# A change to a kernel

A Trainium2 kernel in raw Bass. Each change is traced through the code before it is run; then its result is given, and at the end why.

## The inputs

From the reference program:

~~~python
kernel_name = 'mk_flamingo_gated_d2_seqx_r8_1cd242'
~~~

The reference program's inputs, by name, type and shape:

~~~text
x: float32 [32, 128, 128]
ctx_1024: float32 [32, 77, 128]
g_xattn: float32 [2]
g_ffn: float32 [2]
L0_xattn_wq: float32 [128, 1024]
L0_xattn_wk: float32 [128, 1024]
L0_xattn_wv: float32 [128, 1024]
L0_xattn_wo: float32 [1024, 128]
L0_xattn_bo: float32 [128]
L0_xattn_w1: float32 [128, 512]
L0_xattn_b1: float32 [512]
L0_xattn_w2: float32 [512, 128]
L0_xattn_b2: float32 [128]
L0_xattn_ln1_g: float32 [128]
L0_xattn_ln1_b: float32 [128]
L0_xattn_ln2_g: float32 [128]
L0_xattn_ln2_b: float32 [128]
L0_ffn_gate_w: float32 [64, 128]
L0_ffn_gate_bias: float32 [64]
L0_ffn_Wg: float32 [64, 88, 128]
L0_ffn_Wu: float32 [64, 88, 128]
L0_ffn_Wd: float32 [64, 128, 88]
L0_ffn_Sg: float32 [176, 128]
L0_ffn_Su: float32 [176, 128]
L0_ffn_Sd: float32 [128, 176]
L1_xattn_Wq: float32 [32, 128]
L1_xattn_bq: float32 [32]
L1_xattn_Wk: float32 [32, 128]
L1_xattn_bk: float32 [32]
L1_xattn_Wv: float32 [128, 128]
L1_xattn_bv: float32 [128]
L1_ffn_scale: float32 [128]
L1_ffn_gate_w: float32 [16, 128]
L1_ffn_gate_b: float32 [16]
L1_ffn_mlp1_w: float32 [16, 256, 128]
L1_ffn_mlp1_b: float32 [16, 256]
L1_ffn_mlp2_w: float32 [16, 128, 128]
L1_ffn_mlp2_b: float32 [16, 128]
~~~

## The kernel

This version passes the check below. Parts that the changes do not touch are left out, as marked.

~~~python
import math
from contextlib import ExitStack
import numpy as np
import concourse.bass as bass
from concourse import mybir
F32 = mybir.dt.float32
BF16 = mybir.dt.bfloat16
I32 = mybir.dt.int32
U32 = mybir.dt.uint32
ALU = mybir.AluOpType
ACT = mybir.ActivationFunctionType
AX_X = mybir.AxisListType.X
P = 128
D = 128
B = 32
NC_CTX = 77
# ... lines 17 to 20 left out
E1, K1 = 16, 4
QK = 32
EPS = 1e-5
CHUNKS = 2
TC = B // CHUNKS
G = 4
GC = TC // G
SLOTS = TC * P * TOPK // P + E
SS = SLOTS // G
BIG = 65536.0
GONE = -1e30
LIMIT, ALPHA = 7.0, 1.702
V_LN1G, V_LN1B, V_LN2G, V_LN2B, V_B1, V_SCALE, V_BM1 = 0, 1, 2, 3, 4, 8, 9
V_BQ, V_BK, V_GATES, V_END = 25, 26, 27, 31
R_LN1G, R_LN1B, R_BO, R_B2, R_BV, R_GBIAS, R_GB1, R_END = 0, 128, 256, 384, 512, 640, 704, 720
C_ID, C_UP, C_STEP, C_SLOT, C_HOT = 0, 128, 256, 272, 274
# ... lines 37 to 39 left out
    def done(self, ins):
        ins.then_inc(self.sem, 1)
        self.k += 1
    def wait(self):
        self.eng.wait_ge(self.sem, self.base + self.k)
    def step(self, ins):
        self.done(ins)
        self.wait()
# ... lines 48 to 54 left out
def build(nc, a):
    one = lambda i: bass.ds(i, 1)
    ctx = ExitStack()
    with ctx:
        def sb(name, shape, dt=F32):
            return ctx.enter_context(nc.sbuf_tensor("sb_" + name, shape, dt))
        def sem(name):
            return ctx.enter_context(nc.semaphore(name))
        X = sb("X", [P, B, D])
        Yf = sb("Y", [P, B * D])
        Y = Yf[:, :].rearrange("p (b d) -> p b d", b=B)
        XR = sb("XR", [P, TC, D])
        WGU = sb("WGU", [P, E, 1 + 2 * EI])
        RW_ = sb("RW", [P, E * D])
        WD = RW_[0:EI, :].rearrange("p (e d) -> p e d", e=E)
# ... lines 70 to 72 left out
        AW = sb("AW", [P, 4096])
        WQ, WK = AW[:, 0:1024], AW[:, 1024:2048]
        WH = AW[:, 2048:4096].rearrange("p (h d) -> p h d", h=H)
        A1 = sb("A1", [P, 7 * 1024])
# ... lines 77 to 79 left out
        VEC = sb("VEC", [P, V_END])
        ROWS = sb("ROWS", [P, R_END])
        CON = sb("CON", [P, C_HOT])
# ... lines 83 to 88 left out
        SELB = sb("SELB", [P, TC, E], BF16)
        CSB = sb("CSB", [P, TC, E], BF16)
# ... lines 91 to 93 left out
        ZT = sb("ZT", [P, G * D])
        BS = sb("BS", [P, TC, 6])
        ST = sb("ST", [P, 7, TC])
# ... lines 97 to 104 left out
        PS = ctx.enter_context(nc.psum_tensor("PS", [P, 8, 512], F32))
        ID = CON[:, C_ID:C_ID + P]
# ... lines 107 to 117 left out
        RS, RC, RA, RB, RK = (RT5[:, 1024 * i:1024 * (i + 1)] for i in range(5))
# ... lines 119 to 123 left out
        EHT = [A1[0:EI, 4608 + 512 * i:5120 + 512 * i] for i in range(2)]
        YB = [A1[:, 5632 + 512 * i:6144 + 512 * i].rearrange("p (t n) -> p t n", t=G) for i in range(2)]
        W1E = RT5[:, 0:2048].rearrange("p (e n) -> p e n", e=E1)
        W2E = RT5[:, 2048:4096].rearrange("p (e n) -> p e n", e=E1)
        LW = RT5[:, 4096:5120]
        WQT, WKT, WVT1, GW1 = LW[:, 0:32], LW[:, 32:64], LW[:, 64:192], LW[:, 192:208]
        B2E = LW[0:E1, 208:336]
        RBC = RW_[:, :].rearrange("p (e n) -> p e n", e=E1)
        GBUF = [Yf[:, 1024 * i:1024 * (i + 1)] for i in range(4)]
        CG = AW[0:NC_CTX, 0:512].rearrange("p (t n) -> p t n", t=G)
        CT = AW[:, 512:512 + G * NC_CTX]
        KP = AW[0:QK, 1024:1024 + G * NC_CTX]
# ... lines 136 to 144 stand in the diff
        LB = WGU[:, :, :].rearrange("p e n -> p (e n)")
        TT, ZB = LB[:, 0:2048], LB[:, 2048:4096]
        RTF = LB[0:E1, 4096:6144]
        GL, GO = (LB[:, 7168 + 320 * i:7488 + 320 * i].rearrange("p (t e) -> p t e", t=TC) for i in range(2))
# ... lines 149 to 154 stand in the diff
        te_d = nc.dram_tensor("slot_experts", [CHUNKS, SLOTS], I32).ap()
        ld_c, ld_w, ld_m, ld_r, ld_wgu, ld_wd, ld_l = (sem(n) for n in (
# ... lines 157 to 176 left out
        e_t, e_te, e_gu, e_si, e_h, e_ht, e_hte, e_y, e_ye = (sem("ex_" + n) for n in (
            "xT", "xT_out", "gu", "silu", "h", "hT", "hT_out", "y", "y_out"))
        e_st = [sem(f"ex_store{i}") for i in range(2)]
        l_g = [sem(f"l2_gather{i}") for i in range(4)]
        l_red, l_cg, l_fin, l_out = sem("l2_reduced"), sem("l2_ctx"), sem("l2_final"), sem("l2_stored")
        l_cap, l_rt = sem("l2_cap"), sem("l2_routing_dram")
        l_rb = [sem(f"l2_routing{i}") for i in range(4)]
        n_k, n_aff, n_xa = sem("l2f_k"), sem("l2r_scale"), sem("l2r_scaled")
        l_h, l_hm, l_sg, l_sx, l_y = (sem("l2_" + n) for n in ("h", "hmin", "glu", "weighted", "y"))
        n_z, n_t, n_te, n_q, n_qe, n_ct, n_cte, n_kv, n_kpe, n_vpe, n_s, n_se, n_sh, n_o = (sem("l2f_" + n) for n in (
            "z", "zT", "zT_out", "q", "q_out", "ctxT", "ctxT_out", "kv", "k_out", "v_out", "scores", "tanh",
            "sigmoid", "o"))
        n_x, n_z2, n_t2, n_t2e, n_g, n_d, n_de, n_r, n_rt, n_rte, n_acce, n_f = (sem("l2r_" + n) for n in (
            "x", "z", "zT", "zT_out", "gate", "diff", "silu", "weights", "wT", "wT_out", "sum_out", "sumT"))
        block = ctx.enter_context(nc.Block())
        def bank(n, k=1, p0=0, p1=P):
            return PS[p0:p1, n:n + k, :].rearrange("p a n -> p (a n)")
# ... lines 194 to 200 left out
        ZBANK, LBANK = (0, 6), (7, 5)
        NGR = B // G
        NIT = NGR * E1
        def t3(x, n=G):
            return x.rearrange("p (t e) -> p t e", t=n)
        def spare(p):
            return 4 + (p + 1) % 2
        def cols(x, g):
            return x[:, g % GC * 512:(g % GC + 1) * 512]
        def tiles(g):
            return slice(g * G, (g + 1) * G)
        def slots(g):
# ... lines 213 to 228 stand in the diff
                nc.scalar.activation(KP, bank(7, 1, 0, QK)[:, 0:G * NC_CTX], ACT.Identity,
# ... lines 230 to 236 stand in the diff
                for t in range(G):
                    i = g % GC * G + t
                    ins = nc.scalar.activation(X[:, g * G + t, :], X[:, g * G + t, :], ACT.Identity,
                                               scale=ST[:, 3, one(i)], bias=ST[:, 4, one(i)])
                ins.then_inc(n_xa, 1)
            def sums(f):
                act.wait_ge(l_y, f * E1 + (E1 + 2))
# ... lines 244 to 258 stand in the diff
                    act.wait_ge(l_sg, j)
                nc.scalar.activation(HM[j % 4], bank(j % 4), ACT.Relu, scale=-1.0,
                                     bias=CAP[:, j % E1:j % E1 + 1]).then_inc(l_hm, 1)
            def unit(j):
                act.wait_ge(l_hm, j + 3)
# ... lines 264 to 304 stand in the diff
            def z(a):
# ... lines 306 to 312 left out
            def values(a):
                dve.wait_ge(n_kv, a + 1)
                v.tensor_tensor(VP, t3(bank(7, 1, 0, NC_CTX)),
                                ROWS[0:NC_CTX, R_BV:R_BV + D].unsqueeze(1).to_broadcast([NC_CTX, G, D]),
                                ALU.add).then_inc(n_vpe, 1)
            def sigmoid(a):
                dve.wait_ge(n_se, a + 1)
                v.tensor_scalar(ZS, ZS, 0.5, 0.5, ALU.mult, ALU.add).then_inc(n_sh, 1)
            def x(a):
                dve.wait_ge(n_o, a + 1)
                v.scalar_tensor_tensor(X[:, tiles(a), :], t3(bank(7)), TG[:, 2:3], X[:, tiles(a), :], ALU.mult,
                                       ALU.add).then_inc(n_x, 1)
                dve.wait_ge(n_x, a + 1)
                bn(X, BS, ([a % GC * G + t for t in range(G)], [a * G + t for t in range(G)]))
# ... lines 327 to 333 stand in the diff
                t1, t2, m, s = ST[:, 3, slots(a)], ST[:, 4, slots(a)], mean[:, slots(a)], rstd[:, slots(a)]
                S.step(v.tensor_scalar(t1, s, TG[:, 3:4], None, ALU.mult))
                S.step(v.scalar_tensor_tensor(t2, t1, -1.0, m, ALU.mult, ALU.mult))
# ... lines 337 to 344 stand in the diff
                S.step(ins)
# ... lines 346 to 363 stand in the diff
            def last(f):
                dve.wait_ge(n_f, f + 1)
                dve.wait_ge(n_xa, f + 1)
                v.scalar_tensor_tensor(X[:, tiles(f), :], t3(bank(spare(f + 1))), TG[:, 3:4], X[:, tiles(f), :], ALU.mult,
                                       ALU.add).then_inc(l_fin, 1)
            def weighted(k):
                dve.wait_ge(l_sg, k + 3)
                if k % 4 == 0:
# ... lines 372 to 449 stand in the diff
            def v(a):
                pe.wait_ge(n_kpe, a + 1)
                for t in range(G):
                    ins = mm(PS[0:NC_CTX, 7, t * D:(t + 1) * D], CT[:, t * NC_CTX:(t + 1) * NC_CTX], WVT1,
                             start=True, stop=True)
# ... lines 455 to 462 stand in the diff
                pe.wait_ge(n_sh, a + 1)
                pe.wait_ge(n_vpe, a + 1)
# ... lines 465 to 467 left out
            def zT(r, p):
                pe.wait_ge(n_z2, r + 1)
# ... lines 470 to 488 stand in the diff
                pe.wait_ge(n_t2e, min(p + 2, NGR))
                for t in range(G):
                    ins = nc.tensor.transpose(PS[:, spare(p), t * P:(t + 1) * P], AT[:, t * P:(t + 1) * P], ID)
                ins.then_inc(n_f, 1)
# ... lines 493 to 544 stand in the diff
            sp.dma_start(CTX[:, 0:G, :], a["ctx"][:, 0:G, :]).then_inc(ld_first, 16)
            for dst, name in ((CON, "con"), (VEC, "vec")):
                sp.dma_start(dst[:], a[name]).then_inc(ld_c, 16)
# ... lines 548 to 564 left out
            for c in range(CHUNKS):
                z = ZERO.unsqueeze(1).to_broadcast([P, SLOTS, D])
                sp.dma_start(xs[c].rearrange("(s p) n -> p s n", p=P), z).then_inc(zeroed, 16)
# ... lines 568 to 573 stand in the diff
                o = c * SS
# ... lines 575 to 578 left out
                def store(i, r):
                    sp.wait_ge(e_ye, o + i + 1)
# ... lines 581 to 586 stand in the diff
                    load(i, i)
                def four(q):
# ... lines 589 to 592 left out
                for q in range(SS // 4 - 1):
                    four(q)
                    if c == 0:
                        if q == 2:
                            sp.wait_ge(t_rw, CHUNKS)
                            for dst, name in ((WQT, "wqT1"), (WKT, "wkT1"), (WVT1, "wvT1"), (GW1, "gw1"), (B2E, "b2e")):
                                sp.dma_start(dst, a[name]).then_inc(ld_l, 16)
                        if q >= 3:
# ... lines 601 to 627 stand in the diff
        @block.gpsimd
        def _(pool):
# ... lines 630 to 671 left out
            for c in range(CHUNKS):
                gather(c)
# ... lines 674 to 679 stand in the diff
                act.wait_ge(wh_mm, i + 1)
                nc.scalar.activation(AW[:, 2048 + 512 * i:2560 + 512 * i], bank(1 + i), ACT.Copy).then_inc(wh_ok, 1)
            def attention(c):
                lo, hi = chunk_tiles(c)
                def qk_in(b):
# ... lines 685 to 687 left out
                    nc.scalar.activation(KNT, PS[:, 0, P:P + NC_CTX], ACT.Identity,
                                         bias=VEC[:, V_LN1B:V_LN1B + 1],
                                         scale=VEC[:, V_LN1G:V_LN1G + 1]).then_inc(a_qk, 1)
# ... lines 691 to 748 left out
                def scores(i):
                    act.wait_ge(r_l, lo + i + 1)
                    nc.scalar.activation(RS[:, 256 * i:256 * (i + 1)], bank(LBANK[i % 2])[:, 0:G * E],
                                         ACT.Sigmoid).then_inc(t_s, 1)
# ... lines 753 to 793 left out
            def experts(c):
# ... lines 795 to 802 left out
                def hT_out(i, u):
                    act.wait_ge(e_ht, o + i + 2)
                    nc.scalar.activation(EHT[u], bank(5, 1, 0, EI), ACT.Copy).then_inc(e_hte, 1)
                def y_out(i, u, first=False):
# ... lines 807 to 813 stand in the diff
                x_out(1)
# ... lines 815 to 817 left out
                def body(i, r, first=False):
                    x_out(i + 2)
                    silu(i + 1, (r + 1) % 2)
                    hT_out(i, r % 2)
# ... lines 822 to 834 stand in the diff
                hT_out(SS - 1, 1)
                y_out(SS - 2, 0)
                y_out(SS - 1, 1)
            for c in range(CHUNKS):
                attention(c)
                mlp(c)
# ... lines 841 to 847 stand in the diff
            S = Steps(dstep, dve)
# ... lines 849 to 890 left out
            def tile_stats(tiles, rms=False, part=None):
                S.wait()
                norms(BS[:, tiles, :], mean[:, tiles], ST[:, 1:3, tiles], ST[:, 3:7, tiles], rms, part)
# ... lines 894 to 907 left out
                def z(b):
                    i = b - lo
                    v.tensor_scalar(ZT[:, 0:D], X[:, b, :], meanx[:, one(i)], bothx[:, one(i)], ALU.subtract, ALU.mult)
                    v.tensor_scalar(ZC, CTX[:, b, :], meanc[:, one(i)], rstdc[:, one(i)],
                                    ALU.subtract, ALU.mult).then_inc(a_z, 1)
# ... lines 913 to 1010 left out
                def body(g):
                    dve.wait_ge(m_t, g + 2)
                    z(g + 2)
                    x(g)
# ... lines 1015 to 1026 left out
                def z(i):
                    for t in range(i * G, (i + 1) * G):
                        ins = v.tensor_scalar(XR[:, t, :], X[:, c * TC + t, :], mean[:, one(t)],
                                              rstd[:, one(t)], ALU.subtract, ALU.mult)
                    ins.then_inc(r_z, 1)
# ... lines 1032 to 1147 left out
            def add_to_x(b, lo):
                S.wait()
                v.scalar_tensor_tensor(X[:, b, :], RED, NSC[:, one(b)], X[:, b, :], ALU.mult, ALU.add).then_inc(l_red, 1)
                dve.wait_ge(l_red, b + 1)
                bn(X, BS, ([b - lo], [b]))
            def experts(c):
# ... lines 1154 to 1165 left out
                if not c:
                    last = CHUNKS - 1
# ... lines 1168 to 1172 left out
                    rows_of_positions(last)
# ... lines 1174 to 1215 stand in the diff
            stats_of(slice(0, G))
# ... lines 1217 to 1220 left out
            for c in range(CHUNKS):
                attention(c)
# ... lines 1223 to 1234 stand in the diff
                for j in range(4):
# ... lines 1236 to 1245 left out
                def q(b):
                    pe.wait_ge(a_qk, b + 1)
                    for j in range(2):
                        ins = mm(PS[:, 1 + j, :], QNT, WQ[:, 512 * j:512 * (j + 1)], start=True, stop=True)
                    ins.then_inc(a_q, 1)
                def k(b):
                    for j in range(2):
                        ins = mm(PS[0:NC_CTX, 3 + j, :], KNT, WK[:, 512 * j:512 * (j + 1)], start=True, stop=True)
                    ins.then_inc(a_k, 1)
# ... lines 1255 to 1306 left out
                def up(g):
                    pe.wait_ge(m_te, g + 1)
                    for n in range(4):
                        mm(bank(1 + n), W1[:, n * P:(n + 1) * P], XT, start=True, stop=True).then_inc(m_h, 1)
# ... lines 1311 to 1393 left out
            def experts(c):
# ... lines 1395 to 1414 left out
                    ins.then_inc(e_ht, 1)
# ... lines 1416 to 1425 stand in the diff
# ... lines 1426 to 1430 left out
                def body(i, r):
                    gu(i + 1, (r + 1) % 4)
                    T(i + 2, (r + 2) % 4)
                    hT(i)
# ... lines 1435 to 1447 stand in the diff
                hT(SS - 1)
# ... lines 1449 to 1459 left out
            pe.wait_ge(ld_wd, 16)
# ... lines 1461 to 1467 stand in the diff
    from concourse.bass_utils import run_bass_kernel_spmd as run
# ... lines 1469 to 1521 left out
~~~

## The check

Each version is built for the chip and then run in the instruction-level simulator with its race detector on. The run must end, and the outputs must be finite and agree with the reference within bounds. A version can fail by a data race, a semaphore race, a deadlock, NaN or inf, wrong values, a read of memory that it has not written, or a refusal by the build. The simulator fills memory that was never written with NaN and refuses most reads of bytes that still belong to an earlier tile. The race detector takes semaphore waits and drains, with what follows from them, as order. Queue order serves between TensorE's matmuls and transposes, except in the row-tile case below; on another engine it does not order a compute instruction's write after an earlier compute instruction's read, whatever the distance. It also counts as data races, when nothing orders them, two engines on one PSUM bank and 32-partition quadrant, reads included; two matmuls from different row tiles of one tiling mode into one bank and quadrant; and two Pool instructions in which different Q7 cores both read or both write the same 16 partitions, the cores being counted from each operand's start partition. A wait on an engine's compute instruction covers its earlier compute instructions. Most reads of SBUF or PSUM bytes last written under another tensor's name are refused, padding included.

## Change 1, to the kernel above

~~~diff
--- before.py
+++ after.py
@@ -136,9 +136,9 @@
         VP = AW[0:NC_CTX, 1536:2048].rearrange("p (t n) -> p t n", t=G)
         QP = AW[0:QK, 2048:2560]
         ZS = AW[0:NC_CTX, 2560:3072]
-        HM = [A1[:, i:i + 512] for i in (0, 512, 2560, 4608)]
+        HM = [A1[:, i:i + 512] for i in (0, 512, 2048, 4608)]
         SG = [A1[:, 1024 + 512 * i:1536 + 512 * i] for i in range(2)]
-        XTL = A1[:, 2048:2560]
+        XTL = A1[:, 2560:3072]
         SX = [A1[:, i:i + 512] for i in (3072, 3584, 5120, 5632)]
         AT = A1[:, 4096:4608]
         RED, CAP = A1[:, 6656:6656 + D], A1[:, 6784:6784 + E1 + 1]
@@ -149,6 +149,11 @@
         GM8 = LB[:, 7808:7936].rearrange("p (t e) -> p t e", t=TC)
         GD, GSA, GSB, GSEL = (LB[:, 7936 + 256 * i:8192 + 256 * i] for i in range(4))
         GSUM = LB[:, 9856:9856 + TC]
+        TT0, ZB0 = AW[:, 3072:3584], AW[:, 3584:4096]
+        GL0, GO0, GM80 = (AW[:, i:j].rearrange("p (t e) -> p t e", t=G) for i, j in ((832, 912), (912, 992), (992, 1024)))
+        GD0, GSA0, GSB0, GSEL0 = (A1[:, 6816 + 64 * i:6880 + 64 * i] for i in range(4))
+        GSUM0 = A1[:, 7072:7072 + G]
+        RB0 = XR[:, :, :].rearrange("p t d -> p (t d)").rearrange("p (e n) -> p e n", e=4)
         xs = [nc.dram_tensor(f"sorted_rows{c}", [SLOTS * P, D], F32).ap() for c in range(CHUNKS)]
         ys = [nc.dram_tensor(f"sorted_out{c}", [SLOTS * P, D], F32).ap() for c in range(CHUNKS)]
         rt_d = nc.dram_tensor("routing", [B // G, E1, G * P], F32).ap()
@@ -213,16 +218,31 @@
             return slice(g % GC * G, (g % GC + 1) * G)
         def small(x, g):
             return x[:, g % GC * G * E1:(g % GC + 1) * G * E1]
+        def tt(g):
+            return cols(TT, g) if g else TT0
+        def zb(g):
+            return cols(ZB, g) if g else ZB0
+        def rtf(g):
+            return cols(RTF, g) if g else ZB0[0:E1, :]
+        def gate_rows(g):
+            return (GL[:, slots(g), :], GO[:, slots(g), :], GM8[:, slots(g), :]) if g else (GL0, GO0, GM80)
+        def gate_flat(g):
+            return [small(x, g) for x in (GD, GSA, GSB, GSEL)] if g else [GD0, GSA0, GSB0, GSEL0]
+        def abank(g):
+            return 6 if g >= 2 else 7
+        def rbank(g):
+            return 6 if g else 7
+        EARLY_A, EARLY_R, EARLY_Z = (13, 33), 26, (12, 27, 38)
         def layer2_act(act):
             def xT(a):
                 act.wait_ge(n_t, a + 1)
-                nc.scalar.activation(XTL, bank(6), ACT.Copy).then_inc(n_te, 1)
+                nc.scalar.activation(XTL, bank(abank(a)), ACT.Copy).then_inc(n_te, 1)
             def ctxT(a):
                 act.wait_ge(n_ct, a + 1)
                 nc.scalar.activation(CT, bank(7)[:, 0:G * NC_CTX], ACT.Copy).then_inc(n_cte, 1)
             def q(a):
                 act.wait_ge(n_q, a + 1)
-                nc.scalar.activation(QP, bank(6, 1, 0, QK), ACT.Identity,
+                nc.scalar.activation(QP, bank(abank(a), 1, 0, QK), ACT.Identity,
                                      bias=VEC[0:QK, V_BQ:V_BQ + 1]).then_inc(n_qe, 1)
             def k(a):
                 act.wait_ge(n_k, a + 1)
@@ -230,7 +250,7 @@
                                      bias=VEC[0:QK, V_BK:V_BK + 1]).then_inc(n_kpe, 1)
             def scores(a):
                 act.wait_ge(n_s, a + 1)
-                nc.scalar.activation(ZS, bank(6, 1, 0, NC_CTX), ACT.Tanh,
+                nc.scalar.activation(ZS, bank(abank(a), 1, 0, NC_CTX), ACT.Tanh,
                                      scale=0.5 / math.sqrt(QK)).then_inc(n_se, 1)
             def affine(g):
                 act.wait_ge(n_aff, g + 1)
@@ -244,15 +264,16 @@
                 nc.scalar.activation(AT, bank(4 + f % 2), ACT.Copy).then_inc(n_acce, 1)
             def zT(r, p):
                 act.wait_ge(n_t2, r + 1)
-                nc.scalar.activation(cols(TT, r), bank(spare(p)), ACT.Identity,
+                nc.scalar.activation(tt(r), bank(spare(p) if r else 7), ACT.Identity,
                                      scale=VEC[:, V_SCALE:V_SCALE + 1]).then_inc(n_t2e, 1)
             def silus(r):
                 act.wait_ge(n_d, r + 1)
-                nc.scalar.activation(small(GSA, r), small(GD, r), ACT.Silu)
-                nc.scalar.activation(small(GSB, r), small(GD, r), ACT.Silu, scale=-1.0).then_inc(n_de, 1)
+                gd, ga, gb, _ = gate_flat(r)
+                nc.scalar.activation(ga, gd, ACT.Silu)
+                nc.scalar.activation(gb, gd, ACT.Silu, scale=-1.0).then_inc(n_de, 1)
             def wT(r):
                 act.wait_ge(n_rt, r + 1)
-                nc.scalar.activation(cols(RTF, r), bank(6, 1, 0, E1), ACT.Copy).then_inc(n_rte, 1)
+                nc.scalar.activation(rtf(r), bank(rbank(r), 1, 0, E1), ACT.Copy).then_inc(n_rte, 1)
             def clamp(j):
                 act.wait_ge(l_h, j + 1)
                 if j:
@@ -264,41 +285,61 @@
                 act.wait_ge(l_sx, j + 1)
                 nc.scalar.activation(SG[j % 2], HM[j % 4], ACT.Silu, scale=-ALPHA,
                                      bias=CAP[:, E1:E1 + 1]).then_inc(l_sg, 1)
-            act.sem_inc(l_hm, 2)
-            act.sem_inc(l_sg, 2)
-            for p in range(-2, NGR + 1):
-                a, r, f = p + 2, p + 1, p - 1
-                has_a, has_r, has_f = a < NGR, 0 <= r < NGR, f >= 0
-                if p == 0:
-                    act.wait_ge(l_cap, 1)
-                for e in range(E1):
-                    j = p * E1 + e
-                    if 0 <= j < NIT:
-                        clamp(j)
-                    if 0 <= j - 1 < NIT:
-                        unit(j - 1)
-                    if e == 0 and has_a:
+            def early(i):
+                for a, s in enumerate(EARLY_A):
+                    if i == s:
                         xT(a)
-                    if e == 1 and has_a:
+                    if i == s + 1:
+                        q(a)
+                    if i == s + 2:
                         ctxT(a)
-                    if e == 3 and has_a:
-                        q(a)
-                    if e == 4:
-                        if has_a:
-                            k(a)
-                        if has_f:
-                            sums(f)
-                    if e == 6 and has_r:
-                        zT(r, p)
-                    if e == 7:
-                        if has_a:
-                            scores(a)
-                        if has_r:
-                            affine(r)
-                    if e == 10 and has_r:
-                        silus(r)
-                    if e == 13 and has_r:
-                        wT(r)
+                    if i == s + 3:
+                        k(a)
+                    if i == s + 6:
+                        scores(a)
+                if i == EARLY_R:
+                    zT(0, -1)
+                    affine(0)
+                if i == EARLY_R + 3:
+                    silus(0)
+                if i == EARLY_R + 6:
+                    wT(0)
+            def stream():
+                act.sem_inc(l_hm, 2)
+                act.sem_inc(l_sg, 2)
+                act.wait_ge(l_cap, 1)
+                for p in range(NGR + 1):
+                    a, r, f = p + 2, p + 1, p - 1
+                    has_a, has_r, has_f = a < NGR, r < NGR, f >= 0
+                    for e in range(E1):
+                        j = p * E1 + e
+                        if j < NIT:
+                            clamp(j)
+                        if 0 <= j - 1 < NIT:
+                            unit(j - 1)
+                        if e == 0 and has_a:
+                            ctxT(a)
+                        if e == 1 and has_a:
+                            xT(a)
+                        if e == 3 and has_a:
+                            q(a)
+                        if e == 4:
+                            if has_a:
+                                k(a)
+                            if has_f:
+                                sums(f)
+                        if e == 6 and has_r:
+                            zT(r, p)
+                        if e == 7:
+                            if has_a:
+                                scores(a)
+                            if has_r:
+                                affine(r)
+                        if e == 10 and has_r:
+                            silus(r)
+                        if e == 13 and has_r:
+                            wT(r)
+            return early, stream
         def layer2_dve(dve, S, bn, stats, add_rows, add_to_x):
             v = nc.vector
             mean, rstd, both = (ST[:, i, :] for i in range(3))
@@ -327,7 +368,7 @@
             def z2(a):
                 for t in range(G):
                     i = a % GC * G + t
-                    ins = v.tensor_scalar(t3(ZB, TC)[:, i, :], X[:, a * G + t, :], mean[:, one(i)],
+                    ins = v.tensor_scalar(t3(zb(a))[:, t, :], X[:, a * G + t, :], mean[:, one(i)],
                                           both[:, one(i)], ALU.subtract, ALU.mult)
                 ins.then_inc(n_z2, 1)
             def affine(a):
@@ -337,8 +378,8 @@
                 v.tensor_scalar(t1, t1, 1.0, None, ALU.add).then_inc(n_aff, 1)
             def gate(r):
                 dve.wait_ge(n_g, r + 1)
-                gl, gm, gd = GL[:, slots(r), :], GM8[:, slots(r), :], small(GD, r)
-                S.step(v.tensor_tensor(gl[:, :, 0:E1], t3(bank(6)[:, 0:G * E1]),
+                (gl, _, gm), gd = gate_rows(r), gate_flat(r)[0]
+                S.step(v.tensor_tensor(gl[:, :, 0:E1], t3(bank(rbank(r))[:, 0:G * E1]),
                                        ROWS[:, R_GB1:R_GB1 + E1].unsqueeze(1).to_broadcast([P, G, E1]), ALU.add))
                 for t in range(G):
                     ins = v.max(gm[:, t, :], gl[:, t, 0:E1])
@@ -346,18 +387,19 @@
                 S.step(v.tensor_tensor(t3(gd), gl[:, :, 0:E1], gm[:, :, 0:1].to_broadcast([P, G, E1]), ALU.subtract))
                 v.tensor_scalar(gd, gd, -1.0, None, ALU.add).then_inc(n_d, 1)
             def chosen(r):
-                gl, go, gm = GL[:, slots(r), :], GO[:, slots(r), :], GM8[:, slots(r), :]
+                gl, go, gm = gate_rows(r)
                 S.step(v.memset(gm[:, :, K1:8], GONE))
                 for t in range(G):
                     ins = v.match_replace(go[:, t, :], gm[:, t, :], gl[:, t, :], 2 * GONE)
                 S.step(ins)
-                S.done(v.tensor_scalar(t3(small(GSEL, r)), go[:, :, 0:E1], 2 * GONE, None, ALU.is_equal))
+                S.done(v.tensor_scalar(t3(gate_flat(r)[3]), go[:, :, 0:E1], 2 * GONE, None, ALU.is_equal))
             def softmax(r):
-                ga, gb, sm = small(GSA, r), small(GSB, r), GSUM[:, slots(r)]
+                _, ga, gb, sel = gate_flat(r)
+                sm = GSUM[:, slots(r)] if r else GSUM0
                 dve.wait_ge(n_de, r + 1)
                 S.step(v.reciprocal(gb, gb))
                 S.step(v.tensor_tensor(ga, ga, gb, ALU.mult))
-                S.step(v.tensor_tensor(ga, ga, small(GSEL, r), ALU.mult))
+                S.step(v.tensor_tensor(ga, ga, sel, ALU.mult))
                 S.step(v.tensor_reduce(sm, t3(ga), AX_X, ALU.add))
                 S.step(v.reciprocal(sm, sm))
                 v.tensor_tensor(t3(ga), t3(ga), sm.unsqueeze(2).to_broadcast([P, G, E1]), ALU.mult).then_inc(n_r, 1)
@@ -372,78 +414,111 @@
                     dve.wait_ge(l_rb[k // 4 % 4], 16 * (k // E1 + 1))
                 if k >= 2:
                     dve.wait_ge(l_y, k - 1)
-                v.scalar_tensor_tensor(SX[k % 4], SG[k % 2], (LIMIT + 1.0) / ALPHA, RBC[:, k % E1, :],
+                weights = RBC[:, k % E1, :] if k >= 4 else RB0[:, k, :]
+                v.scalar_tensor_tensor(SX[k % 4], SG[k % 2], (LIMIT + 1.0) / ALPHA, weights,
                                        ALU.mult, ALU.mult).then_inc(l_sx, 1)
-            dve.wait_ge(ld_l, 16 * 13)
-            dve.sem_inc(l_sx, 2)
-            z(0)
-            z(1)
-            v.memset(CAP[:, E1:E1 + 1], ALPHA * LIMIT)
-            v.tensor_scalar(CAP[:, 0:E1], VEC[:, V_BM1:V_BM1 + E1], -1.0, LIMIT, ALU.mult, ALU.add).then_inc(l_cap, 1)
-            S.done(v.memset(GL[:, :, E1:E1 + 4], GONE))
-            for p in range(-2, NGR + 1):
-                a, r, f = p + 2, p + 1, p - 1
-                has_a, has_r, has_f = a < NGR, 0 <= r < NGR, f >= 0
-                new = a + 1 if 2 <= a + 1 < NGR else 0
-                added = [p * G + (TC + t) for t in range(G)] if 0 <= p < GC else []
-                for e in range(E1):
-                    k = p * E1 + e - 2
-                    if 0 <= k < NIT:
-                        weighted(k)
-                    if added and e in (0, 4, 6, 9):
-                        t = (0, 4, 6, 9).index(e)
-                        add_rows(added[t], t)
-                    if added and e in (1, 5, 7, 10):
-                        add_to_x(added[(1, 5, 7, 10).index(e)], TC)
-                    if e == 1 and new >= GC:
-                        stats(slots(new), False, 0)
-                    if e == 2 and new >= GC:
-                        stats(slots(new), False, 1)
-                    if e == 3 and new:
-                        z(new)
-                    if e == 6 and has_a:
+            def early(i):
+                for a, s in enumerate(EARLY_Z):
+                    if i == s:
+                        stats(slots(a), False)
+                        z(a)
+                for a, s in enumerate(EARLY_A):
+                    if i == s + 5:
                         values(a)
-                    if e == 8:
-                        if has_a:
-                            sigmoid(a)
-                        if has_f:
-                            last(f)
-                    if e == 9 and has_r:
-                        gate(r)
-                    if e == 10 and has_r:
-                        chosen(r)
-                    if e == 11:
-                        if has_a:
-                            x(a)
-                        if has_r:
-                            softmax(r)
-                    if e == 13 and has_a:
+                    if i == s + 7:
+                        sigmoid(a)
+                    if i == s + 9:
+                        x(a)
+                    if i == s + 10:
                         stats(slots(a), True, 0)
-                    if e == 14 and has_a:
+                    if i == s + 11:
                         stats(slots(a), True, 1)
-                    if e == 15 and has_a:
-                        z2(a)
+                    if i == s + 12:
+                        if a == 0:
+                            z2(a)
                         affine(a)
+                if i == 2:
+                    S.done(v.memset(GL0[:, :, E1:E1 + 4], GONE))
+                if i == EARLY_R + 2:
+                    gate(0)
+                    chosen(0)
+                if i == EARLY_R + 4:
+                    softmax(0)
+            def stream():
+                dve.wait_ge(ld_l, 16 * 13)
+                dve.sem_inc(l_sx, 2)
+                v.memset(CAP[:, E1:E1 + 1], ALPHA * LIMIT)
+                v.tensor_scalar(CAP[:, 0:E1], VEC[:, V_BM1:V_BM1 + E1], -1.0, LIMIT, ALU.mult, ALU.add).then_inc(l_cap, 1)
+                S.done(v.memset(GL[:, :, E1:E1 + 4], GONE))
+                z2(1)
+                adds_at = [8 + 9 * t // 2 for t in range(TC)]
+                for p in range(NGR + 1):
+                    a, r, f = p + 2, p + 1, p - 1
+                    has_a, has_r, has_f = a < NGR, r < NGR, f >= 0
+                    new = a + 1 if a + 1 < NGR else 0
+                    for e in range(E1):
+                        j = p * E1 + e
+                        if 0 <= j - 2 < NIT:
+                            weighted(j - 2)
+                        if j in adds_at:
+                            t = adds_at.index(j)
+                            add_rows(TC + t, t % 4)
+                        if j - 1 in adds_at:
+                            add_to_x(TC + adds_at.index(j - 1), TC)
+                        if e == 6 and has_a:
+                            values(a)
+                        if e == 8:
+                            if has_a:
+                                sigmoid(a)
+                            if has_f:
+                                last(f)
+                        if e == 9 and has_r:
+                            gate(r)
+                        if e == 10 and has_r:
+                            chosen(r)
+                        if e == 11:
+                            if has_a:
+                                x(a)
+                            if has_r:
+                                softmax(r)
+                        if e == 12 and new:
+                            stats(slots(new), False, 0)
+                        if e == 13:
+                            if new:
+                                stats(slots(new), False, 1)
+                            if has_a:
+                                stats(slots(a), True, 0)
+                        if e == 14:
+                            if new:
+                                z(new)
+                            if has_a:
+                                stats(slots(a), True, 1)
+                        if e == 15 and has_a:
+                            z2(a)
+                            affine(a)
+            return early, stream
         def layer2_pe(pe):
             mm = nc.tensor.matmul
             def xT(a):
                 pe.wait_ge(n_z, a + 1)
-                if a >= 2:
-                    pe.wait_ge(n_rte, a - 1)
-                for t in range(G):
-                    ins = nc.tensor.transpose(PS[:, 6, t * P:(t + 1) * P], ZT[:, t * D:(t + 1) * D], ID)
+                if a:
+                    pe.wait_ge(n_rte, max(a - 1, 1))
+                for t in range(G):
+                    ins = nc.tensor.transpose(PS[:, abank(a), t * P:(t + 1) * P], ZT[:, t * D:(t + 1) * D], ID)
                 ins.then_inc(n_t, 1)
             def ctxT(a):
                 pe.wait_ge(l_cg, a * 16 + 16)
                 if a:
                     pe.wait_ge(n_x, a)
+                if a < 2:
+                    pe.wait_ge(n_qe, a + 1)
                 for t in range(G):
                     ins = nc.tensor.transpose(PS[:, 7, t * NC_CTX:(t + 1) * NC_CTX], CG[:, t, :],
                                               ID[0:NC_CTX, 0:NC_CTX])
                 ins.then_inc(n_ct, 1)
             def q(a):
                 pe.wait_ge(n_te, a + 1)
-                mm(bank(6, 1, 0, QK), WQT, XTL, start=True, stop=True).then_inc(n_q, 1)
+                mm(bank(abank(a), 1, 0, QK), WQT, XTL, start=True, stop=True).then_inc(n_q, 1)
             def k(a):
                 pe.wait_ge(n_cte, a + 1)
                 mm(bank(7, 1, 0, QK)[:, 0:G * NC_CTX], WKT, CT, start=True, stop=True).then_inc(n_k, 1)
@@ -455,8 +530,10 @@
                 ins.then_inc(n_kv, 1)
             def scores(a):
                 pe.wait_ge(n_qe, a + 1)
-                for t in range(G):
-                    ins = mm(PS[0:NC_CTX, 6, t * P:(t + 1) * P], KP[:, t * NC_CTX:(t + 1) * NC_CTX],
+                if a < 2:
+                    pe.wait_ge(n_vpe, a + 1)
+                for t in range(G):
+                    ins = mm(PS[0:NC_CTX, abank(a), t * P:(t + 1) * P], KP[:, t * NC_CTX:(t + 1) * NC_CTX],
                              QP[:, t * P:(t + 1) * P], start=True, stop=True)
                 ins.then_inc(n_s, 1)
             def out(a):
@@ -470,19 +547,19 @@
                 if p >= 1:
                     pe.wait_ge(n_acce, p)
                 for t in range(G):
-                    ins = nc.tensor.transpose(PS[:, spare(p), t * P:(t + 1) * P], t3(ZB, TC)[:, r % GC * G + t, :], ID)
+                    ins = nc.tensor.transpose(PS[:, spare(p) if r else 7, t * P:(t + 1) * P], t3(zb(r))[:, t, :], ID)
                 ins.then_inc(n_t2, 1)
             def gate(r, a):
                 pe.wait_ge(n_t2e, r + 1)
                 pe.wait_ge(n_se, min(a + 1, NGR))
                 for t in range(G):
-                    ins = mm(PS[:, 6, t * E1:(t + 1) * E1], cols(TT, r)[:, t * P:(t + 1) * P], GW1, start=True, stop=True)
+                    ins = mm(PS[:, rbank(r), t * E1:(t + 1) * E1], tt(r)[:, t * P:(t + 1) * P], GW1, start=True, stop=True)
                 ins.then_inc(n_g, 1)
             def wT(r):
                 pe.wait_ge(n_r, r + 1)
                 for t in range(G):
-                    ins = nc.tensor.transpose(PS[0:E1, 6, t * P:(t + 1) * P],
-                                              t3(small(GSA, r))[:, t, :], ID)
+                    ins = nc.tensor.transpose(PS[0:E1, rbank(r), t * P:(t + 1) * P],
+                                              t3(gate_flat(r)[1])[:, t, :], ID)
                 ins.then_inc(n_rt, 1)
             def sums(f, p):
                 pe.wait_ge(n_acce, f + 1)
@@ -493,52 +570,77 @@
             def up(j):
                 if j >= 2:
                     pe.wait_ge(l_hm, j - 1)
-                mm(bank(j % 4), W1E[:, j % E1, :], cols(TT, j // E1), start=True, stop=True).then_inc(l_h, 1)
+                mm(bank(j % 4), W1E[:, j % E1, :], tt(j // E1), start=True, stop=True).then_inc(l_h, 1)
             def down(k):
                 g, e = k // E1, k % E1
                 if e == 0:
                     pe.wait_ge(n_rte, g + 1)
                     if g >= 2:
                         pe.wait_ge(l_fin, g - 1)
-                    mm(bank(4 + g % 2), B2E, cols(RTF, g), start=True, stop=False)
+                    mm(bank(4 + g % 2), B2E, rtf(g), start=True, stop=False)
                 pe.wait_ge(l_sx, k + 3)
                 mm(bank(4 + g % 2), W2E[:, e, :], SX[k % 4], start=False, stop=(e == E1 - 1)).then_inc(l_y, 1)
-            pe.wait_ge(ld_l, 16 * 13)
-            pe.wait_ge(e_hte, CHUNKS * SS)
-            pe.wait_ge(e_ye, CHUNKS * SS)
-            pe.sem_inc(l_y, 2)
-            for p in range(-2, NGR + 1):
-                a, r, f = p + 2, p + 1, p - 1
-                has_a, has_r, has_f = a < NGR, 0 <= r < NGR, f >= 0
-                for e in range(E1):
-                    j = p * E1 + e
-                    if 0 <= j < NIT:
-                        up(j)
-                    if 0 <= j - 4 < NIT:
-                        down(j - 4)
-                    if e == 0 and has_a:
+            def early(i):
+                if i == EARLY_A[0]:
+                    pe.wait_ge(ld_l, 16 * 13)
+                for a, s in enumerate(EARLY_A):
+                    if i == s:
                         xT(a)
-                    if e == 1 and has_a:
+                    if i == s + 1:
+                        q(a)
+                    if i == s + 2:
                         ctxT(a)
-                    if e == 2 and has_a:
-                        q(a)
-                    if e == 3 and has_a:
+                    if i == s + 3:
                         k(a)
-                    if e == 5:
-                        if has_a:
-                            v(a)
-                        if has_r:
-                            zT(r, p)
-                    if e == 6 and has_a:
+                    if i == s + 4:
+                        v(a)
+                    if i == s + 6:
                         scores(a)
-                    if e == 7 and has_f:
-                        sums(f, p)
-                    if e == 8 and has_r:
-                        gate(r, a)
-                    if e == 10 and has_a:
+                    if i == s + 8:
                         out(a)
-                    if e == 12 and has_r:
-                        wT(r)
+                if i == EARLY_R:
+                    zT(0, -1)
+                if i == EARLY_R + 1:
+                    gate(0, 0)
+                if i == EARLY_R + 6:
+                    wT(0)
+            def stream():
+                pe.wait_ge(e_hte, CHUNKS * SS)
+                pe.sem_inc(l_y, 2)
+                for p in range(NGR + 1):
+                    a, r, f = p + 2, p + 1, p - 1
+                    has_a, has_r, has_f = a < NGR, r < NGR, f >= 0
+                    for e in range(E1):
+                        j = p * E1 + e
+                        if j < NIT:
+                            up(j)
+                        if 0 <= j - 4 < NIT:
+                            down(j - 4)
+                        if e == 0 and has_a:
+                            ctxT(a)
+                        if e == 1 and has_a:
+                            if p == 0:
+                                pe.wait_ge(e_ye, CHUNKS * SS)
+                            xT(a)
+                        if e == 3 and has_a:
+                            q(a)
+                            k(a)
+                        if e == 5:
+                            if has_a:
+                                v(a)
+                            if has_r:
+                                zT(r, p)
+                        if e == 6 and has_a:
+                            scores(a)
+                        if e == 7 and has_f:
+                            sums(f, p)
+                        if e == 8 and has_r:
+                            gate(r, a)
+                        if e == 10 and has_a:
+                            out(a)
+                        if e == 12 and has_r:
+                            wT(r)
+            return early, stream
         @block.sync
         def _(sp):
             sp.dma_start(X[:, 0:G, :], a["x"][:, 0:G, :]).then_inc(ld_first, 16)
@@ -568,6 +670,22 @@
             sp.dma_start(WGU[:, :, :], a["wgu"]).then_inc(ld_wgu, 16)
             sp.wait_ge(a_y, B + 1)
             sp.dma_start(WD, a["wd"]).then_inc(ld_wd, 16)
+            def next_context(g):
+                sp.wait_ge(n_ct, g)
+                sp.dma_start(CG[:, :, :], a["ctx"][:, tiles(g), :]).then_inc(l_cg, 16)
+            def routing_to_dram(g):
+                sp.wait_ge(n_rte, g + 1)
+                sp.dma_start(rt_d[g], rtf(g)).then_inc(l_rt, 16)
+            def routing(g, part):
+                if part == 0:
+                    sp.wait_ge(l_rt, 16 * (g + 1))
+                if g:
+                    sp.wait_ge(l_sx, g * E1 - E1 + 4 * part + 6)
+                elif part:
+                    sp.wait_ge(e_y, CHUNKS * SS)
+                dst = RBC[:, 4 * part:4 * part + 4, :] if g + part else RB0
+                src = rt_d[g:g + 1, 4 * part:4 * part + 4, :].rearrange("g e n -> g (e n)").to_broadcast([P, 4 * G * P])
+                sp.dma_start(dst.rearrange("p e n -> p (e n)"), src).then_inc(l_rb[part], 16)
             def rows_of(t, step):
                 return t[bass.ds(step * (G * P), G * P), :].rearrange("(p t) n -> p t n", p=P)
             for c in range(CHUNKS):
@@ -581,6 +699,8 @@
                     sp.dma_start(rows_of(ys[c], i), YB[r % 2][:, :, :]).then_inc(e_st[r % 2], 16)
                 if c == 0:
                     sp.wait_ge(r_x, B // G)
+                else:
+                    sp.dma_start(CG[:, :, :], a["ctx"][:, 0:G, :]).then_inc(l_cg, 16)
                 for i in range(4):
                     if c:
                         sp.wait_ge(e_h, o - 4 + i + 2)
@@ -601,27 +721,26 @@
                             dst, name = (W1E, "w1e") if q % 2 else (W2E, "w2e")
                             part = slice((q - 3) // 2 * 4, (q - 3) // 2 * 4 + 4)
                             sp.dma_start(dst[:, part, :], a[name][:, part, :]).then_inc(ld_l, 16)
+                    if c and q in (5, 10):
+                        next_context(q // 5)
+                    if c and q == 9:
+                        routing_to_dram(0)
+                    if c and q == 10:
+                        routing(0, 0)
                 for r in range(4):
                     store(SS - 4 + r, r)
-            sp.dma_start(CG[:, :, :], a["ctx"][:, 0:G, :]).then_inc(l_cg, 16)
-            def routing(g, part):
-                if g:
-                    sp.wait_ge(l_sx, g * E1 - E1 + 4 * part + 6)
-                src = rt_d[g:g + 1, 4 * part:4 * part + 4, :].rearrange("g e n -> g (e n)").to_broadcast([P, 4 * G * P])
-                sp.dma_start(RBC[:, 4 * part:4 * part + 4, :].rearrange("p e n -> p (e n)"), src).then_inc(l_rb[part], 16)
-            for p in range(-2, NGR + 1):
+            for part in range(1, 3):
+                routing(0, part)
+            for p in range(NGR + 1):
                 if p + 3 < NGR:
-                    sp.wait_ge(n_ct, p + 3)
-                    sp.dma_start(CG[:, :, :], a["ctx"][:, tiles(p + 3), :]).then_inc(l_cg, 16)
-                if 0 <= p < NGR:
+                    next_context(p + 3)
+                if p < NGR:
                     routing(p, 3)
                 if p >= 1:
                     sp.wait_ge(l_fin, p)
                     sp.dma_start(a["out"][:, tiles(p - 1), :], X[:, tiles(p - 1), :]).then_inc(l_out, 16)
-                if 0 <= p + 1 < NGR:
-                    sp.wait_ge(n_rte, p + 2)
-                    sp.dma_start(rt_d[p + 1], cols(RTF, p + 1)).then_inc(l_rt, 16)
-                    sp.wait_ge(l_rt, 16 * (p + 2))
+                if p + 1 < NGR:
+                    routing_to_dram(p + 1)
                     for part in range(3):
                         routing(p + 1, part)
             sp.wait_ge(l_out, 16 * NGR)
@@ -674,6 +793,7 @@
         @block.scalar
         def _(act):
             S = Steps(astep, act)
+            early, stream = layer2_act(act)
             act.wait_ge(ld_c, 32)
             nc.scalar.activation(TG[:], VEC[:, V_GATES:V_GATES + 4], ACT.Tanh).then_inc(gates, 1)
             for i in range(4):
@@ -807,7 +927,7 @@
                     act.wait_ge(e_y, o + i + 1)
                     if not first:
                         act.wait_ge(e_st[u], i * 8 + (16 * (o // 2) - 8 * u))
-                    nc.scalar.activation(YB[u][:, :, :].rearrange("p t n -> p (t n)"), bank(6 + u),
+                    nc.scalar.activation(YB[u][:, :, :].rearrange("p t n -> p (t n)"), bank(6),
                                          ACT.Copy).then_inc(e_ye, 1)
                 x_out(0)
                 silu(0, 0)
@@ -822,13 +942,14 @@
                     y_out(i - 1, (r - 1) % 2, first)
                 body(1, 1, c == 0)
                 body(2, 2, c == 0)
-                with act.Fori(0, (SS - 8) // 4) as q:
-                    for r in range(4):
-                        body(q * 4 + (3 + r), 3 + r)
-                i = 3 + (SS - 8)
-                while i + 2 < SS:
+                if c == 0:
+                    with act.Fori(0, (SS - 8) // 4) as q:
+                        for r in range(4):
+                            body(q * 4 + (3 + r), 3 + r)
+                for i in range(3 if c else 3 + (SS - 8), SS - 2):
                     body(i, i % 4)
-                    i += 1
+                    if c:
+                        early(i)
                 silu(SS - 1, 1)
                 hT_out(SS - 2, 0)
                 y_out(SS - 3, 1)
@@ -841,7 +962,7 @@
                 route(c)
             for c in range(CHUNKS):
                 experts(c)
-            layer2_act(act)
+            stream()
         @block.vector
         def _(dve):
             v = nc.vector
@@ -1174,42 +1295,22 @@
                 h(0, 0)
                 def body(i, r):
                     h(i + 1, (r + 1) % 4)
-                done = 0
                 if c:
-                    done = 3 * 12
                     dve.wait_ge(r_x, CHUNKS * GC)
                     start = (c - 1) * TC
-                    def twelve(q):
-                        for r in range(12):
-                            body(q * 12 + r, r % 4)
-                            if r % 3 == 1:
-                                add_rows(q * 4 + (start + r // 3), r // 3)
-                            if r % 3 == 2:
-                                add_to_x(q * 4 + (start + r // 3), start)
-                    S.loop(0, 3, twelve, 16 + 3 * 12)
-                    b = start + 12
-                    for i in range(done, SS - 4):
+                    for i in range(SS - 1):
                         body(i, i % 4)
                         if i % 3 == 1:
-                            add_rows(b, b % 4)
+                            add_rows(start + i // 3, i // 3 % 4)
                         if i % 3 == 2:
-                            add_to_x(b, start)
-                            b += 1
-                    done = SS - 4
-                if done < SS - 4:
+                            add_to_x(start + i // 3, start)
+                        early(i)
+                    add_to_x(start + TC - 1, start)
+                else:
                     def four(q):
                         for r in range(4):
                             body(q * 4 + r, r)
-                    S.loop(done // 4, SS // 4 - 1, four, 3 * 4)
-                if c:
-                    body(SS - 4, 0)
-                    add_to_x(b, start)
-                    body(SS - 3, 1)
-                    add_rows(b + 1, (b + 1) % 4)
-                    body(SS - 2, 2)
-                    add_to_x(b + 1, start)
-                    tile_stats(slice(0, TC))
-                else:
+                    S.loop(0, SS // 4 - 1, four, 3 * 4)
                     for i in range(SS - 4, SS - 1):
                         body(i, i % 4)
             dve.wait_ge(ld_first, 32)
@@ -1223,12 +1324,14 @@
                 mlp(c)
                 route(c)
             dve.sem_inc(e_h, 1)
+            early, stream = layer2_dve(dve, S, bn, tile_stats, add_rows, add_to_x)
             for c in range(CHUNKS):
                 experts(c)
-            layer2_dve(dve, S, bn, tile_stats, add_rows, add_to_x)
+            stream()
         @block.tensor
         def _(pe):
             mm = nc.tensor.matmul
+            early, stream = layer2_pe(pe)
             pe.wait_ge(ld_c, 32)
             pe.wait_ge(ld_wh, 32)
             for i in range(4):
@@ -1416,10 +1519,10 @@
                 def down(i, u):
                     e = slot_experts(pe, c, i)
                     pe.wait_ge(e_hte, o + i + 1)
-                    if not isinstance(i, int) or i + o >= 2:
-                        pe.wait_ge(e_ye, o + i - 1)
+                    if not isinstance(i, int) or i + o >= 1:
+                        pe.wait_ge(e_ye, o + i)
                     for t in range(G):
-                        ins = mm(PS[:, 6 + u, t * D:(t + 1) * D], EHT[u][:, t * P:(t + 1) * P], WD[:, e[t], :],
+                        ins = mm(PS[:, 6, t * D:(t + 1) * D], EHT[u][:, t * P:(t + 1) * P], WD[:, e[t], :],
                                  start=True, stop=True)
                     ins.then_inc(e_y, 1)
                 T(0, 0)
@@ -1435,13 +1538,14 @@
                     down(i - 1, (r - 1) % 2)
                 body(1, 1)
                 body(2, 2)
-                with pe.Fori(0, (SS - 8) // 4) as q:
-                    for r in range(4):
-                        body(q * 4 + (3 + r), (3 + r) % 4)
-                i = 3 + (SS - 8)
-                while i + 2 < SS:
+                if c == 0:
+                    with pe.Fori(0, (SS - 8) // 4) as q:
+                        for r in range(4):
+                            body(q * 4 + (3 + r), (3 + r) % 4)
+                for i in range(3 if c else 3 + (SS - 8), SS - 2):
                     body(i, i % 4)
-                    i += 1
+                    if c:
+                        early(i)
                 gu(SS - 1, 3)
                 hT(SS - 2)
                 down(SS - 3, 1)
@@ -1461,7 +1565,7 @@
             pe.sem_inc(e_ht, 1)
             for c in range(CHUNKS):
                 experts(c)
-            layer2_pe(pe)
+            stream()
 _OUT = "out"
 def kernel(**inputs):
     import concourse.bacc as bacc
~~~

### Trace

1. The hunks in order.
- Buffers: `HM[2]` moves to A1 2048:2560 and `XTL` to 2560:3072. New group-0 buffers `TT0`, `ZB0`, `GL0`, `GO0`, `GM80` are in AW, `GD0`..`GSUM0` in the A1 tail, `RB0` over XR.
- Helpers `tt`, `zb`, `rtf`, `abank`, `rbank`; tables `EARLY_A`, `EARLY_R`, `EARLY_Z`.
- ACT, DVE and PE layer-2 code splits into `early(i)`, called in chunk 1's expert loop, and `stream()`, p from 0.
- DVE: chunk-1 `add_rows`/`add_to_x` move to `adds_at`; `z2(1)` moves into the stream; `weighted` takes `RB0` for k<4.
- PE: extra waits `n_qe`, `n_vpe`, `n_rte`; the `e_ye` wait moves to p=0, e=1.
- SP: context loads, `routing_to_dram(0)` and `routing(0,0)` move into chunk 1's loop.
- Experts: y uses bank 6 alone, `down` waits `e_ye >= o+i`; chunk 1 is unrolled.

2. Sizes. The old DVE tail (12 per trip, three trips, `SS - 4`, the last adds) fits SS=48. New DVE trips i=0..46 do `add_rows(i//3)` at 1,4,..,46 (tiles 0..15) and `add_to_x` at 2,..,44 (0..14), with tile 15 after. ACT and PE call `early` for 3..45. Their last event is 33+8=41; DVE's is 33+12=45. Nothing is skipped.

3. Are groups complete before `stats` at `EARLY_Z` 12, 27, 38? Tile 3 is added at 11, tile 7 at 23, tile 11 at 35. Yes. In the stream, `adds_at` = 8,12,17,21,26,30,35,39,44,48,53,57,62,66,71,75, each added one later. Group 4's stats are at j=28 (last add 22), group 7's at 76, after that trip's `add_to_x`. Closed.

4. Can the early chain deadlock? DVE z(0) at 12, PE xT at 13, ACT xT at 13, PE q at 14, ctxT at 15 waiting `n_qe` from ACT 14, k at 16, v at 17, values at 18, scores at 19 waiting `n_vpe` from DVE 18, sigmoid 20, out 21, x 22, z2 25, zT 26, gate 27/28, silus 29, softmax 30, wT 32, xT(1) at 33 waiting `n_rte >= 1`. Each event needs only trips at or before its own on the other engines. SP's `n_ct >= 1` after q=5 (PE 15), `n_rte >= 1` after q=9 (32) and `n_ct >= 2` after q=10 (35) come late enough. Closed.

5. Bank 7. xT is read by ACT and released by `n_te`; q by `n_qe`; ctxT by `n_cte`; k by `n_kpe`; v by `n_vpe`; scores by `n_sh` through `n_se`. x(0) releases it through z2 before zT(0); then `n_t2e`, `n_r`, `n_rte`. ctxT(2) waits `n_x >= 2`. Every reader finishes before the next PE write.

6. Bank 6. `down(i)` waits `e_ye >= o+i`, that is y_out(i-1), which ACT reaches in trip i before early(i). At the end down(47) waits y_out(46), fed by down(46). xT(2) in bank 6 follows `e_ye, CHUNKS * SS`. Closed.

7. Could ACT's in-place affine(1) change X before `z2(1)` reads it, since `n_aff` now rises at i=45? ACT's zT(1) at e=6 waits `n_t2 >= 2`, PE's zT(1) waits `n_z2 >= 2`, and affine(1) follows at e=7. That orders it.

8. RBC lies over WD in RW. Part 0 of group 0 goes to `RB0`; parts 1..3 wait `e_y, CHUNKS * SS`, so all reads of WD are done. `routing(1,0)` waits `l_sx >= 6`, after weighted(3). `weights` takes RBC only from k=4. RB0 over XR depends on the routing scatter, whose lines are left out; so do `XTL` and AW during the experts. No finding there.

9. Now the A1 reuse as experts hand over to the stream. `YB` i=0 is A1 5632:6144 and `SX` is at 3072, 3584, 5120, 5632, so `SX[3]` is exactly `YB[0]`. Slot 46 (u=0) is written by `y_out(SS - 2, 0)` and read by the store `sp.dma_start(rows_of(ys[c], i), YB[r % 2][:, :, :]).then_inc(e_st[r % 2], 16)`. Does anything order that DMA's read before DVE's write in weighted(3)?

weighted(3) runs at j=5 and waits `l_sg >= 6` and `l_y >= 2` only; `l_rb` is waited only for k%4==0. The `l_sg` chain goes to ACT unit(3), PE up(3) and earlier ones. PE's new wait there is `e_ye >= 96`, which says ACT filled YB, not that the store has read it. ACT's last `e_st[0]` wait, in y_out(46), is for slot 44's store.

10. Does `l_rb[0] >= 16` at k=0 help? `routing(0, 0)` is issued at q==10, before `store(SS - 4 + r, r)` for slots 44..47. Parts 1 and 2 are issued afterwards, but `weighted(3)` does not wait for them. `l_cg` for group 2 also comes at q==10, before the store.

11. How did the old version order it? `added` began at p=0, e=0: `add_rows(16, 0)` came at j=0, before weighted(0) at j=2. Those rows are gathered from `ys[1]`, which cannot be read until all its stores have completed; the gather lines are left out, but correct values require that wait. The first add now comes at `adds_at[0]` = 8, after weighted(3) at j=5. The order that add supplied is gone, and no printed wait on `e_st` replaces it. The suspicion stands.

12. Other A1 users: HM[3] at 4608 (EHT[0]) and SX[2] at 5120 (EHT[1]) follow ACT's y_out(47), which waits `e_y >= 96`, with weighted(2) reaching it through `l_sg`. `GSEL0` and `GSUM0` end at 7076, inside 7168. CAP ends at 6801, below 6816. Only SX[3] meets a DMA reader.

13. Weighing: the chains and PSUM banks close on printed waits. The write of SX[3] in weighted(3) has no path from slot 46's store out of YB[0]. The detector counts that whatever the timing. Moving the chunk-1 adds to j=8 removes the order, so the forecast is a data race in SBUF; the overlays whose lines are left out could only add another.

Verdict before the run: it fails with a data race (chance of passing: 9 in 100).

### Result

The version failed with a data race.

~~~text
RaceCondition: Single-core race (core 0)
WRITE(sb_A1) without proper synchronization with prior op READ(sb_A1) that updates ex_store0 to 768, but this WRITE only waited on ex_store0 >= 752. The prior op is SDMA packets on HWDGE queue of SP (qSPDynamicHW) engines 0,1,2,3,4,5,6,7,8,9,10,11,12,13,14,15 (#230 on engine 0).
Prior Instruction I-481 :  SP DMACopy wait:S[ex_y_out]>=95 out=[dt.float32@sorted_out1_set+3014656:[[512, 128], [1, 512]]] in=[dt.float32@sb_A1_set+5632:[[7168, 128], [1, 512]]] queue=qSPDynamicHW mode=Copy oob_is_err=True cce_op=AluOpType.bypass single_packet=False ant_dge_precooked=True  update:S[ex_store0]+=16
Current Instruction I-7224 : DVE TensorScalarPtr wait:S[l2_y]>=2 out=[dt.float32@sb_A1_set+5632:[[7168, 128], [1, 512]]] in=[dt.float32@sb_A1_set+1536:[[7168, 128], [1, 512]], 4.700352526439483, dt.float32@sb_XR_set+1536:[[2048, 128], [1, 512]]] op0=AluOpType.mult reverse0=False op1=AluOpType.mult reverse1=False apply_transpose=False is_tensor_scalar_addr=False is_scalar_tensor_tensor=True is_tensor_tensor_scan=False negate_second_output=False  update:S[l2_weighted]++1
~~~

## Trying a fix

Steps 9 to 11 found this fault. I-481 is slot 46's store out of `YB[0]`, raising ex_store0 to 768; I-7224 is `weighted(3)` writing `SX[3]` at A1 5632, ordered only after 752. The write needs the full count, `CHUNKS * SS * 8`, before it; `YB[1]` meets no stream buffer.

~~~diff
--- before.py
+++ after.py
@@ -415,4 +415,6 @@
                 if k >= 2:
                     dve.wait_ge(l_y, k - 1)
+                if k == 3:
+                    dve.wait_ge(e_st[0], CHUNKS * SS * 8)
                 weights = RBC[:, k % E1, :] if k >= 4 else RB0[:, k, :]
                 v.scalar_tensor_tensor(SX[k % 4], SG[k % 2], (LIMIT + 1.0) / ALPHA, weights,
~~~

Even slots number 24 in each chunk, and each store adds 16, so `e_st[0]` ends at exactly 768 and the wait covers every read of `YB[0]`. The stores depend on `e_ye` and on early events, never on `weighted(3)`, so no cycle arises, and no later increment can race with the wait. The remaining risk is a second fault in overlays of XR, AW or A1 whose lines are left out. Chance of passing: 81 in 100.

The patched version passed the check.

The run confirms that one wait for 768 at k=3 closes the pair and that the check finds nothing further; the patched version was not run on a chip. It cures the fault with no more order than this reuse needs. It gives up the overlap of `weighted(3)`, and of the DVE work queued behind it, with slot 46's store.

## Why change 1 failed

The deciding rule is the checker's: an engine's write over bytes that an earlier DMA reads must be ordered, directly or through other waits, after that DMA's completion. The Trainium skill's DMA page agrees that only the full increment shows a DMA to be complete. An earlier count shows only that the buffer was free to refill.

Before the change, the add for tile 16 ran ahead of `weighted(0)` and likely protected the bytes, through gather lines that are left out. A chip too could store overwritten rows, though timing may hide it (not run).

The trace in hindsight. Step 9 decided it: it found the shared bytes, slot 46's store and an ACT wait that stands for slot 44's store only. Steps 10 and 11 ruled out `l_rb[0]` and named the lost add.

Recounted: ACT's last wait is 46·8 + 16·24 = 752, the store ends at 768, and the first stream add, at j=8, follows `weighted(3)` at j=5.

Step 11's protection by the gather rests on left-out lines, as step 8's overlays do; step 12's claim that only `SX[3]` meets a DMA reader covers the printed lines.

To carry over. When work is moved later in a stream, list which buffer reuses its waits were protecting, and check that each overlaid write is still ordered after every earlier reader of those bytes. For an engine's write after a DMA's read, that means the completion of every such DMA, the last included, not the count waited on before the last refill.
